# A change to a kernel

A Trainium2 kernel in raw Bass. Each change is traced through the code before it is run; then its result is given, and at the end why.

## The inputs

From the reference program:

~~~python
kernel_name = 'mk_conv_preact_d1_conv_nchw128_79d41f'
_drawn_inputs = setup_inputs
def setup_inputs(seed: int = 0):
    np.random.seed(seed)
    _w = jnp.asarray
    def _rec_inputs():
        import jax
        import jax.numpy as jnp
        _gk = jax.random.key(seed)
        x = -8.268e-05 + 0.9999 * jax.random.normal(jax.random.fold_in(_gk, 1), (8, 128, 224, 224), jnp.float32)
        return x
    x = _rec_inputs()
    def _L0_conv_setup():
        import jax, jax.numpy as jnp
        import numpy as np
        WS = 7
        NUM_HEADS = 4
        key = jax.random.key(seed)
        k1, k2, k3 = jax.random.split(key, 3)
        B, C, H, W = (8, 128, 224, 224)
        x = jax.random.normal(k1, (B, C, H, W), dtype=jnp.float32)
        w_qkv = jax.random.normal(k2, (3 * C, C), dtype=jnp.float32) * C ** (-0.5)
        w_proj = jax.random.normal(k3, (C, C), dtype=jnp.float32) * C ** (-0.5)
        return {'x': x, 'w_qkv': w_qkv, 'w_proj': w_proj}
    _L0_conv_all = _L0_conv_setup()
    _L0_conv_in = {k: v for k, v in _L0_conv_all.items() if k in ('w_qkv', 'w_proj', )}
    del _L0_conv_all
    return {
        "x": x,
        "L0_conv_w_qkv": _L0_conv_in["w_qkv"],
        "L0_conv_w_proj": _L0_conv_in["w_proj"],
    }
def setup_inputs(seed=0):
    import zlib
    import numpy as np
    out = dict(_drawn_inputs(seed))
    spreads = {}
    factors = {}
    for name, (base, spread) in spreads.items():
        noise = np.random.default_rng([zlib.crc32(name.encode()), seed]).standard_normal(out[name].shape)
        drawn = base * np.exp(spread * noise) if base else spread * noise
        out[name] = jnp.asarray(drawn.astype(out[name].dtype))
    for name, factor in factors.items():
        out[name] = (out[name] * factor).astype(out[name].dtype)
    return out
~~~

## The kernel

This version passes the check below. Lines that stand in the diff are not repeated here, as marked.

~~~python
import concourse.bass as bass
from concourse import mybir
from contextlib import ExitStack
def window_attention_groupnorm_kernel(nc, x, w_qkv_t, w_proj_t, group_mean, out):
    FP32 = mybir.dt.float32
    ALU = mybir.AluOpType
    ACT = mybir.ActivationFunctionType
    AX = mybir.AxisListType
    B, C, H, W = x.shape
    WS = 7
    N = WS * WS
    NH = 4
    HD = C // NH
    SCALE = HD ** -0.5
    EPS = 1e-5
    GP = 64
    P = 128
    assert C == P and H % WS == 0 and W % WS == 0
    STRIPS = H // WS
    STRIP = WS * W
# ... lines 21 to 44 stand in the diff
            return ctx.enter_context(nc.sbuf_tensor(name, shape, FP32))
        def pb(name, shape):
            return ctx.enter_context(nc.psum_tensor(name, shape, FP32))
        def sem(name):
# ... lines 49 to 100 stand in the diff
        s_s = sem("scores_ready")
        s_max = sem("max_ready")
        s_sub = sem("max_subtracted")
# ... lines 104 to 116 stand in the diff
        def wait_alone(eng, *waits):
# ... lines 118 to 412 stand in the diff
    from concourse.bass_utils import run_bass_kernel_spmd
    nc = bacc.Bacc("TRN2", target_bir_lowering=False, num_devices=1)
    arrays = {
        "x": np.ascontiguousarray(x),
        "w_qkv_t": np.ascontiguousarray(np.asarray(L0_conv_w_qkv).T),
        "w_proj_t": np.ascontiguousarray(np.asarray(L0_conv_w_proj).T),
        "group_mean": np.kron(np.eye(32, dtype=np.float32), np.full((4, 4), 0.25, np.float32)),
    }
    dt = mybir.dt.float32
    args = [nc.dram_tensor(n, a.shape, dt, kind="ExternalInput").ap() for n, a in arrays.items()]
    out = nc.dram_tensor("out", arrays["x"].shape, dt, kind="ExternalOutput").ap()
    window_attention_groupnorm_kernel(nc, *args, out)
    r = run_bass_kernel_spmd(nc, [arrays], core_ids=[0])
    return r.results[0]["out"]
~~~

## The check

Each version is built for the chip and then run in the instruction-level simulator with its race detector on. The run must end, and the outputs must be finite and agree with the reference within bounds. A version can fail by a data race, a semaphore race, a deadlock, NaN or inf, wrong values, a read of memory that it has not written, or a refusal by the build. The simulator fills memory that was never written with NaN and refuses most reads of bytes that still belong to an earlier tile.

## Change 1, to the kernel above

~~~diff
--- before.py
+++ after.py
@@ -21,24 +21,23 @@
     OCT = 8
     PAIRS = OCT // 2
     OPS = W // WS // OCT
-    OW = OCT * WS
     TOK = OCT * N
-    COLS = PAIRS * N
-    NSTRIP = B * STRIPS
-    NOCT = NSTRIP * OPS
     SLOTS = 2
     BODY = SLOTS * OPS
-    ITERS = NSTRIP // SLOTS
+    IPI = STRIPS // SLOTS
+    NOCT = B * STRIPS * OPS
     BANK = 512
-    RING = 4
-    SCH = 2 * STRIP
+    PAIR_COLS = BANK // 2
+    VRING = 4
+    SBUFS = 2
+    BN = 448
+    SCH = BODY * BN
     SN = H * W // SCH
-    SBUFS = 4
-    BN = 448
-    BNS = SCH // BN
+    LAST_STATS = IPI - 1
+    assert SN * SCH == H * W and SN < LAST_STATS + 1 and SN % SBUFS == 0
     x_strip = x.rearrange("b c (s r) w -> b c s (r w)", r=WS)
     out_strip = out.rearrange("b c (s r) w -> b c s (r w)", r=WS)
-    x_chunk = x.rearrange("b c (s r) w -> b c s (r w)", r=2 * WS)
+    x_chunk = x.rearrange("b c h w -> b c (h w)").rearrange("b c (n k) -> b c n k", k=SCH)
     ctx = ExitStack()
     with ctx:
         def sb(name, shape):
@@ -49,52 +48,54 @@
             return ctx.enter_context(nc.semaphore(name))
         w_qkv = sb("w_qkv", [P, 3 * C])
         w_proj = sb("w_proj", [P, C])
-        gmat = sb("gmat", [P, P])
+        group = sb("group", [P, P])
         x_stat = sb("x_stat", [P, SBUFS, SCH])
-        bn = sb("bn", [P, SN * BNS, 6])
+        bn = sb("bn", [P, SN * BODY, 6])
         mv = sb("mv", [P, 2])
-        mv_all = sb("mv_all", [P, 2, B])
-        gmean = sb("gmean", [P, B])
-        dev = sb("dev", [P, B])
-        dev2 = sb("dev2", [P, B])
-        spread = sb("spread", [P, B])
-        gvar = sb("gvar", [P, B])
-        minus_half = sb("minus_half", [P, B])
-        rstd = sb("rstd", [P, B])
-        gm_rstd = sb("gm_rstd", [P, B])
-        coef_all = sb("coef_all", [P, B, 2])
-        coef = sb("coef", [P, SLOTS, 2])
+        gmean = sb("gmean", [P, 1])
+        dev = sb("dev", [P, 1])
+        dev2 = sb("dev2", [P, 1])
+        spread = sb("spread", [P, 1])
+        gvar = sb("gvar", [P, 1])
+        minus_half = sb("minus_half", [P, 1])
+        gm_rstd = sb("gm_rstd", [P, 1])
+        coef_next = sb("coef_next", [P, 2])
+        coef = sb("coef", [P, 2])
         x_in = sb("x_in", [P, SLOTS, STRIP])
         x_out = sb("x_out", [P, SLOTS, STRIP])
         xn = sb("xn", [P, 2, OCT, GP])
-        qk = sb("qk", [P, 2, 2, OCT, GP])
-        v_sb = sb("v_sb", [P, RING, PAIRS, C])
-        att = sb("att", [P, RING, NH, COLS])
-        smax = sb("smax", [P, COLS])
-        half = sb("half", [P, 2, COLS])
-        den = sb("den", [P, 2, COLS])
-        lden = sb("lden", [P, COLS])
-        rden = sb("rden", [P, 2, COLS])
-        ao = sb("ao", [P, 2, OCT, N])
-        ps_all = pb("ps_all", [P, 8, BANK])
-        ps_s = ps_all[:, 0:4, 0:COLS]
-        VB, KB, QB, OB = 4, 5, 6, 7
+        keys = sb("keys", [P, 2, OCT, GP])
+        queries = sb("queries", [P, 2, OCT, NH, N])
+        values = sb("values", [P, VRING, PAIRS, C])
+        att = sb("att", [P, 2, PAIRS, NH, N])
+        smax = sb("smax", [P, PAIRS, N])
+        half = sb("half", [P, PAIRS, 2, N])
+        den = sb("den", [P, 2, PAIRS, N])
+        rden = sb("rden", [P, PAIRS, N])
+        attended = sb("attended", [P, 2, OCT, N])
+        ps_s = pb("ps_scores", [P, PAIRS, PAIR_COLS])
+        ps_v = pb("ps_v", [P, PAIRS, C])
+        ps_k = pb("ps_k", [P, BANK])
+        ps_q = pb("ps_q", [P, BANK])
+        ps_o = pb("ps_attended", [P, 2, BANK])
+        ps_p = pb("ps_projected", [P, BANK])
+        GCOL = BANK - 1
+        scores_ps = ps_s[:, :, 0:NH * N].rearrange("p a (h n) -> p a h n", h=NH)
         s_w = sem("weights_loaded")
         s_passed = sem("waits_passed")
-        s_xs = [sem(f"stat_loaded{i}") for i in range(SBUFS)]
+        s_pad = sem("pads_zeroed")
+        s_xs = [sem(f"stat_chunk_loaded{i}") for i in range(SBUFS)]
         s_bn = sem("bn_done")
-        s_agg = sem("bn_aggregated")
-        s_mv = sem("mean_var_kept")
-        s_gm = sem("group_mean_ready")
-        s_c = sem("coef_steps_dve")
-        s_gv = sem("group_var_ready")
-        s_cp = sem("coef_steps_pool")
-        s_pad = sem("pads_zeroed")
+        s_mv = sem("channel_stats_ready")
+        s_gm = sem("group_mean_in_psum")
+        s_c = sem("group_steps_done")
+        s_gv = sem("group_var_in_psum")
+        s_cp = sem("coef_steps_done")
         s_x = [sem(f"strip_loaded{i}") for i in range(SLOTS)]
         s_st = [sem(f"strip_stored{i}") for i in range(SLOTS)]
-        s_cc = sem("coef_chosen")
         s_xn = sem("normalised")
-        s_qk_ps = sem("qk_in_psum")
+        s_q_ps = sem("q_in_psum")
+        s_k_ps = sem("k_in_psum")
         s_v_ps = sem("v_in_psum")
         s_qk = sem("qk_copied")
         s_v = sem("v_copied")
@@ -104,13 +105,14 @@
         s_e = sem("exp_ready")
         s_half = sem("half_sums_ready")
         s_den = sem("denominator_ready")
-        s_ln = sem("log_ready")
         s_r = sem("reciprocal_ready")
         s_a = sem("weights_normalised")
         s_o_ps = sem("attended_in_psum")
         s_o = sem("attended_copied")
         s_p = sem("projected")
         s_res = sem("residual_added")
+        GROUP_STEPS = 5
+        COEF_STEPS = 4
         def need(eng, semaphore, value):
             if not isinstance(value, int) or value > 0:
                 eng.wait_ge(semaphore, value)
@@ -118,295 +120,340 @@
             for semaphore, value in waits:
                 need(eng, semaphore, value)
             eng.sem_inc(s_passed, 1)
-        def iterations(eng, body):
-            body(0)
-            with eng.Fori(1, ITERS - 1) as i:
-                body(i)
-            body(ITERS - 1)
         def octet_pixels(buffer, slot, o):
             part = buffer[:, slot, :].rearrange("p (r w c) -> p w r c", r=WS, c=WS)
             return part[:, o * OCT:(o + 1) * OCT, :, :]
+        def ahead(i, o, by):
+            return i + (o + by) // BODY, (o + by) % BODY
+        def number(i, o):
+            return i * BODY + o
         block = ctx.enter_context(nc.Block())
         @block.sync
         def _(sp):
+            def one(view, b, s):
+                if isinstance(b, int) and isinstance(s, int):
+                    return view[b, :, s, :]
+                pick = lambda v: slice(v, v + 1) if isinstance(v, int) else bass.ds(v, 1)
+                return view[pick(b), :, pick(s), :].rearrange("a c s w -> (a c s) w")
+            def load(b, s, slot):
+                sp.dma_start(x_in[:, slot, :], one(x_strip, b, s)).then_inc(s_x[slot], 16)
+            def stat_load(b, n, buf):
+                need(sp, s_bn, (b * SN + n - SBUFS + 1))
+                sp.dma_start(x_stat[:, buf, :], one(x_chunk, b, n)).then_inc(s_xs[buf], 16)
+            def iteration(b, j, next_strips):
+                for slot in range(SLOTS):
+                    sp.wait_ge(s_res, number(b * IPI + j, (slot + 1) * OPS))
+                    sp.dma_start(one(out_strip, b, j * SLOTS + slot),
+                                 x_out[:, slot, :]).then_inc(s_st[slot], 16)
+                    if next_strips:
+                        load(next_strips[0], next_strips[1] + slot, slot)
+            def image(b, last=False):
+                with sp.Fori(0, SN // SBUFS - 1) as turn:
+                    for k in range(SBUFS):
+                        j = turn * SBUFS + k
+                        iteration(b, j, (b, j * SLOTS + SLOTS))
+                        if not last:
+                            stat_load(b + 1, j + SBUFS, k)
+                for j in range(SN - SBUFS, IPI - 1):
+                    iteration(b, j, (b, j * SLOTS + SLOTS))
+                if not last:
+                    iteration(b, IPI - 1, (b + 1, 0))
+                else:
+                    iteration(b, IPI - 1, None)
             sp.dma_start(w_qkv[:, :], w_qkv_t).then_inc(s_w, 16)
             sp.dma_start(w_proj[:, :], w_proj_t).then_inc(s_w, 16)
-            sp.dma_start(gmat[:, :], group_mean).then_inc(s_w, 16)
-            def stat_load(b, n):
-                sp.dma_start(x_stat[:, n % SBUFS, :], x_chunk[b, :, n, :]
-                             if isinstance(b, int) else
-                             x_chunk[bass.ds(b, 1), :, n, :].rearrange("a c w -> (a c) w")
-                             ).then_inc(s_xs[n % SBUFS], 16)
+            sp.dma_start(group[:, :], group_mean).then_inc(s_w, 16)
             for n in range(SN):
-                if n >= SBUFS:
-                    sp.wait_ge(s_bn, n - SBUFS + 1)
-                stat_load(0, n)
-            with sp.Fori(1, B) as b:
-                for n in range(SN):
-                    sp.wait_ge(s_bn, b * SN + (n - SBUFS + 1))
-                    stat_load(b, n)
-            def at(view, s):
-                if isinstance(s, int):
-                    return view[s // STRIPS, :, s % STRIPS, :]
-                return view[bass.ds(s // STRIPS, 1), :, bass.ds(s % STRIPS, 1), :].rearrange(
-                    "a c s w -> (a c s) w")
-            def load(s, slot):
-                sp.dma_start(x_in[:, slot, :], at(x_strip, s)).then_inc(s_x[slot], 16)
-            def body(i):
-                for slot in range(SLOTS):
-                    s = i * SLOTS + slot
-                    sp.wait_ge(s_res, s * OPS + OPS)
-                    sp.dma_start(at(out_strip, s), x_out[:, slot, :]).then_inc(s_st[slot], 16)
-                    if not (isinstance(i, int) and i == ITERS - 1):
-                        load(s + SLOTS, slot)
+                stat_load(0, n, n % SBUFS)
             for slot in range(SLOTS):
-                load(slot, slot)
-            iterations(sp, body)
+                load(0, slot, slot)
+            for n in range(SBUFS):
+                stat_load(1, n, n)
+            image(0)
+            with sp.Fori(1, B - 1) as b:
+                for n in range(SBUFS):
+                    stat_load(b + 1, n, n)
+                image(b)
+            image(B - 1, last=True)
             for slot in range(SLOTS):
-                sp.wait_ge(s_st[slot], 16 * ITERS)
+                sp.wait_ge(s_st[slot], 16 * B * IPI)
         @block.gpsimd
         def _(pool):
             pool.memset(xn[:, :, :, :], 0.0).then_inc(s_pad, 1)
-            pool.memset(qk[:, :, :, :, :], 0.0).then_inc(s_pad, 1)
+            pool.memset(keys[:, :, :, :], 0.0).then_inc(s_pad, 1)
+            pool.memset(queries[:, :, :, :, :], 0.0).then_inc(s_pad, 1)
             pool.memset(minus_half[:, :], -0.5).then_inc(s_pad, 1)
-            pool.wait_ge(s_pad, 3)
-            pool.wait_ge(s_c, 5)
-            pool.tensor_tensor(rstd[:, :], gvar[:, :], minus_half[:, :], ALU.pow).then_inc(s_cp, 1)
-            pool.wait_ge(s_cp, 1)
-            pool.tensor_tensor(gm_rstd[:, :], gmean[:, :], rstd[:, :], ALU.mult).then_inc(s_cp, 1)
-            pool.tensor_copy(coef_all[:, :, 0], rstd[:, :]).then_inc(s_cp, 1)
-            pool.wait_ge(s_cp, 3)
-            pool.tensor_scalar(coef_all[:, :, 1], gm_rstd[:, :], -1.0, 0.0, ALU.mult,
-                               ALU.add).then_inc(s_cp, 1)
-            pool.wait_ge(s_cp, 4)
-            def choose_coef(i, slot):
-                s = i * SLOTS + slot
-                b = s // STRIPS
-                src = coef_all[:, b, :] if isinstance(b, int) else \
-                    coef_all[:, bass.ds(b, 1), :].rearrange("p a t -> p (a t)")
-                pool.tensor_copy(coef[:, slot, :], src).then_inc(s_cc, 1)
-                pool.wait_ge(s_cc, s + 1)
-            def normalise(i, o, slot_iter):
-                slot = o // OPS
-                if o % OPS == 0:
-                    choose_coef(i, slot)
-                    pool.wait_ge(s_x[slot], 16 * i + 16)
-                g = i * BODY + o
-                wait_alone(pool, (s_v_ps, g - 1))
+            pool.wait_ge(s_pad, 4)
+            def coefficients(b):
+                done = b * (COEF_STEPS + 1)
+                pool.wait_ge(s_c, b * GROUP_STEPS + GROUP_STEPS)
+                pool.tensor_tensor(coef_next[:, 0:1], gvar[:, :], minus_half[:, :],
+                                   ALU.pow).then_inc(s_cp, 1)
+                pool.wait_ge(s_cp, done + 1)
+                pool.tensor_tensor(gm_rstd[:, :], gmean[:, :], coef_next[:, 0:1],
+                                   ALU.mult).then_inc(s_cp, 1)
+                wait_alone(pool, (s_cp, done + 2))
+                pool.tensor_scalar(coef_next[:, 1:2], gm_rstd[:, :], -1.0, 0.0, ALU.mult,
+                                   ALU.add).then_inc(s_cp, 2)
+            def choose(b):
+                wait_alone(pool, (s_cp, b * (COEF_STEPS + 1) + COEF_STEPS))
+                pool.tensor_copy(coef[:, :], coef_next[:, :]).then_inc(s_cp, 1)
+                wait_alone(pool, (s_cp, b * (COEF_STEPS + 1) + COEF_STEPS + 1))
+            def normalise(i, o):
+                g = number(i, o)
+                wait_alone(pool, (s_x[o // OPS], 16 * i + 16), (s_v_ps, g - 1))
                 dst = xn[:, o % 2, :, 0:N].rearrange("p w (r c) -> p w r c", r=WS)
-                pool.tensor_scalar(dst, octet_pixels(x_in, slot, o % OPS), coef[:, slot, 0:1],
-                                   coef[:, slot, 1:2], ALU.mult, ALU.add).then_inc(s_xn, 1)
+                pool.tensor_scalar(dst, octet_pixels(x_in, o // OPS, o % OPS), coef[:, 0:1],
+                                   coef[:, 1:2], ALU.mult, ALU.add).then_inc(s_xn, 1)
             def sum_heads(i, o):
-                g = i * BODY + o
-                a = att[:, o % RING, :, :]
+                g = number(i, o)
+                a = att[:, o % 2, :, :, :]
                 pool.wait_ge(s_e, g + 1)
-                pool.tensor_tensor(half[:, :, :], a[:, 0:2, :], a[:, 2:4, :],
+                pool.tensor_tensor(half[:, :, :, :], a[:, :, 0:2, :], a[:, :, 2:4, :],
                                    ALU.add).then_inc(s_half, 1)
                 pool.wait_ge(s_half, g + 1)
-                pool.tensor_tensor(den[:, o % 2, :], half[:, 0, :], half[:, 1, :],
+                pool.tensor_tensor(den[:, o % 2, :, :], half[:, :, 0, :], half[:, :, 1, :],
                                    ALU.add).then_inc(s_den, 1)
-            def body(i):
+            def iteration(i, next_image=None, last=False):
                 for o in range(BODY):
-                    if not (isinstance(i, int) and i == ITERS - 1 and o >= BODY - 2):
-                        if o + 2 < BODY:
-                            normalise(i, o + 2, i)
-                        else:
-                            normalise(i + 1, o + 2 - BODY, i)
+                    ni, no = ahead(i, o, 2)
+                    if no == 0 and next_image is not None:
+                        choose(next_image)
+                    if not (last and o + 2 >= BODY):
+                        normalise(ni, no)
                     sum_heads(i, o)
-            normalise(0, 0, 0)
-            normalise(0, 1, 0)
-            iterations(pool, body)
+            coefficients(0)
+            choose(0)
+            normalise(0, 0)
+            normalise(0, 1)
+            def image(b, last=False):
+                with pool.Fori(0, LAST_STATS) as j:
+                    iteration(b * IPI + j)
+                if last:
+                    iteration(b * IPI + IPI - 1, last=True)
+                else:
+                    coefficients(b + 1)
+                    iteration(b * IPI + IPI - 1, next_image=b + 1)
+            with pool.Fori(0, B - 1) as b:
+                image(b)
+            image(B - 1, last=True)
         @block.scalar
         def _(act):
-            def copy_qkv(i, o):
-                g = i * BODY + o
-                act.wait_ge(s_qk_ps, g + 1)
-                src = ps_all[:, KB:QB + 1, 0:TOK].rearrange("p b (w n) -> p b w n", n=N)
-                act.activation(qk[:, o % 2, :, :, 0:N], src, ACT.Copy).then_inc(s_qk, 1)
-                act.wait_ge(s_v_ps, g + 1)
-                act.activation(v_sb[:, o % RING, :, :],
-                               ps_all[:, VB, :].rearrange("p (a c) -> p a c", a=PAIRS),
-                               ACT.Copy).then_inc(s_v, 1)
+            def copy_qk(i, o):
+                g = number(i, o)
+                act.wait_ge(s_q_ps, g + 1)
+                for h in range(NH):
+                    rows = slice(h * HD, (h + 1) * HD)
+                    act.activation(queries[rows, o % 2, :, h, :],
+                                   ps_q[rows, 0:TOK].rearrange("p (w n) -> p w n", n=N), ACT.Copy)
+                act.wait_ge(s_k_ps, g + 1)
+                act.activation(keys[:, o % 2, :, 0:N],
+                               ps_k[:, 0:TOK].rearrange("p (w n) -> p w n", n=N),
+                               ACT.Copy).then_inc(s_qk, 1)
+            def copy_v(i, o):
+                act.wait_ge(s_v_ps, number(i, o) + 1)
+                act.activation(values[:, o % VRING, :, :], ps_v[:, :, :], ACT.Copy).then_inc(s_v, 1)
             def exp(i, o):
-                g = i * BODY + o
-                a = att[:, o % RING, :, :]
-                act.wait_ge(s_sub, g + 1)
+                a = att[:, o % 2, :, :, :]
+                act.wait_ge(s_sub, number(i, o) + 1)
                 act.activation(a, a, ACT.Exp, scale=SCALE).then_inc(s_e, 1)
-            def reciprocal(i, o):
-                g = i * BODY + o
-                act.wait_ge(s_den, g + 1)
-                act.activation(lden[:, :], den[:, o % 2, :], ACT.Ln).then_inc(s_ln, 1)
-                act.wait_ge(s_ln, g + 1)
-                act.activation(rden[:, o % 2, :], lden[:, :], ACT.Exp, scale=-1.0).then_inc(s_r, 1)
             def copy_attended(i, o):
-                g = i * BODY + o
-                act.wait_ge(s_o_ps, g + 1)
-                src = ps_all[:, QB:OB + 1, 0:COLS].rearrange("p j (a n) -> p j a n", n=N)
-                dst = ao[:, o % 2, :, :].rearrange("p (a j) n -> p j a n", j=2)
+                act.wait_ge(s_o_ps, number(i, o) + 1)
+                src = ps_o[:, :, 0:PAIRS * N].rearrange("p j (a n) -> p j a n", n=N)
+                dst = attended[:, o % 2, :, :].rearrange("p (a j) n -> p j a n", j=2)
                 act.activation(dst, src, ACT.Copy).then_inc(s_o, 1)
-            def step(i, o, first=False, last=False):
-                if not last:
-                    copy_qkv(*((i, o + 1) if o + 1 < BODY else (i + 1, 0)))
-                before = (i, o - 1) if o else (i - 1, BODY - 1)
-                if not first:
-                    reciprocal(*before)
-                exp(i, o)
-                if not first:
-                    copy_attended(*before)
-            def body(i):
-                whole = isinstance(i, int)
+            def iteration(i, first=False, last=False):
                 for o in range(BODY):
-                    step(i, o, whole and i == 0 and o == 0, whole and i == ITERS - 1 and o == BODY - 1)
-            act.wait_ge(s_pad, 3)
-            copy_qkv(0, 0)
-            iterations(act, body)
-            reciprocal(ITERS - 1, BODY - 1)
-            copy_attended(ITERS - 1, BODY - 1)
+                    following = not (last and o == BODY - 1)
+                    if following:
+                        copy_qk(*ahead(i, o, 1))
+                    exp(i, o)
+                    if following:
+                        copy_v(*ahead(i, o, 1))
+                    if not (first and o == 0):
+                        copy_attended(*ahead(i, o, -1))
+            act.wait_ge(s_pad, 4)
+            copy_qk(0, 0)
+            copy_v(0, 0)
+            iteration(0, first=True)
+            with act.Fori(1, B * IPI - 1) as i:
+                iteration(i)
+            iteration(B * IPI - 1, last=True)
+            copy_attended(B * IPI - 1, BODY - 1)
         @block.tensor
         def _(pe):
-            pe.wait_ge(s_w, 48)
-            pe.wait_ge(s_mv, B)
-            pe.matmul(ps_all[:, 0, 0:B], gmat[:, :], mv_all[:, 0, :], start=True,
-                      stop=True).then_inc(s_gm, 1)
-            pe.wait_ge(s_c, 4)
-            pe.matmul(ps_all[:, 1, 0:B], gmat[:, :], spread[:, :], start=True,
-                      stop=True).then_inc(s_gv, 1)
-            pe.wait_ge(s_c, 5)
+            def group_means(b, projected):
+                wait_alone(pe, (s_mv, b + 1), (s_res, projected))
+                pe.matmul(ps_p[:, GCOL:GCOL + 1], group[:, :], mv[:, 0:1], start=True,
+                          stop=True).then_inc(s_gm, 1)
+                pe.wait_ge(s_c, b * GROUP_STEPS + GROUP_STEPS - 1)
+                pe.matmul(ps_p[:, GCOL:GCOL + 1], group[:, :], spread[:, :], start=True,
+                          stop=True).then_inc(s_gv, 1)
+                wait_alone(pe, (s_c, b * GROUP_STEPS + GROUP_STEPS))
             def project_qkv(i, o):
-                g = i * BODY + o
+                g = number(i, o)
                 tokens = xn[:, o % 2, :, 0:N]
                 pe.wait_ge(s_xn, g + 1)
-                need(pe, s_o, g - 2)
-                pe.matmul(ps_all[:, QB, 0:TOK], w_qkv[:, 0:C], tokens, start=True, stop=True)
-                need(pe, s_res, g - 3)
-                pe.matmul(ps_all[:, KB, 0:TOK], w_qkv[:, C:2 * C], tokens, start=True,
-                          stop=True).then_inc(s_qk_ps, 1)
+                need(pe, s_qk, g)
+                pe.matmul(ps_q[:, 0:TOK], w_qkv[:, 0:C], tokens, start=True,
+                          stop=True).then_inc(s_q_ps, 1)
+                pe.matmul(ps_k[:, 0:TOK], w_qkv[:, C:2 * C], tokens, start=True,
+                          stop=True).then_inc(s_k_ps, 1)
                 need(pe, s_v, g)
                 for a in range(PAIRS):
                     pair = xn[:, o % 2, 2 * a:2 * a + 2, :].rearrange("p j n -> p (j n)")
-                    mm = pe.matmul(ps_all[:, VB, a * C:(a + 1) * C], pair, w_qkv[:, 2 * C:3 * C],
+                    mm = pe.matmul(ps_v[:, a, :], pair, w_qkv[:, 2 * C:3 * C],
                                    start=True, stop=True)
                 mm.then_inc(s_v_ps, 1)
             def scores(i, o):
-                g = i * BODY + o
+                g = number(i, o)
                 pe.wait_ge(s_qk, g + 1)
                 need(pe, s_sub, g)
-                for a in range(PAIRS):
-                    for j in range(2):
-                        for h in range(NH):
-                            rows = slice(h * HD, (h + 1) * HD)
-                            mm = pe.matmul(ps_s[j * GP:(j + 1) * GP, h, a * N:(a + 1) * N],
-                                           qk[rows, o % 2, 0, 2 * a + j, :],
-                                           qk[rows, o % 2, 1, 2 * a + j, 0:N],
-                                           start=True, stop=True)
+                for w in range(OCT):
+                    a, j = w // 2, w % 2
+                    mm = pe.matmul(ps_s[j * GP:(j + 1) * GP, a, 0:NH * N],
+                                   keys[:, o % 2, w, :],
+                                   queries[:, o % 2, w, :, :].rearrange("p h n -> p (h n)"),
+                                   start=True, stop=True)
                 mm.then_inc(s_s, 1)
             def attend(i, o):
-                g = i * BODY + o
-                wait_alone(pe, (s_a, g + 1), (s_qk, NOCT if isinstance(g, int) and g == NOCT - 1 else g + 2),
-                           (s_o, g))
+                g = number(i, o)
+                wait_alone(pe, (s_a, g + 1), (s_o, g))
                 for a in range(PAIRS):
                     for h in range(NH):
                         for j in range(2):
                             rows = slice(j * GP, j * GP + N)
-                            mm = pe.matmul(ps_all[h * HD:(h + 1) * HD, OB if j else QB,
-                                                  a * N:(a + 1) * N],
-                                           v_sb[rows, o % RING, a, h * HD:(h + 1) * HD],
-                                           att[rows, o % RING, h, a * N:(a + 1) * N],
+                            mm = pe.matmul(ps_o[h * HD:(h + 1) * HD, j, a * N:(a + 1) * N],
+                                           values[rows, o % VRING, a, h * HD:(h + 1) * HD],
+                                           att[rows, o % 2, a, h, :],
                                            start=True, stop=True)
                 mm.then_inc(s_o_ps, 1)
             def project(i, o):
-                g = i * BODY + o
+                g = number(i, o)
                 pe.wait_ge(s_o, g + 1)
                 need(pe, s_res, g)
-                pe.matmul(ps_all[:, KB, 0:TOK], w_proj[:, :], ao[:, o % 2, :, :], start=True,
+                pe.matmul(ps_p[:, 0:TOK], w_proj[:, :], attended[:, o % 2, :, :], start=True,
                           stop=True).then_inc(s_p, 1)
-            def step(i, o, g=None):
-                scores(i, o)
-                if g != NOCT - 1:
-                    project_qkv(*((i, o + 1) if o + 1 < BODY else (i + 1, 0)))
-                before = (i, o - 1) if o else (i - 1, BODY - 1)
-                before2 = (i, o - 2) if o >= 2 else (i - 1, BODY + o - 2)
-                if g is None or g >= 2:
-                    if g == NOCT - 1:
-                        pass
-                    pe.wait_ge(s_qk, i * BODY + o + (1 if g == NOCT - 1 else 2))
-                    project(*before2)
-                if g is None or g >= 1:
-                    attend(*before)
-            def body(i):
+            def iteration(i, first=False, last=False):
                 for o in range(BODY):
-                    step(i, o, i * BODY + o if isinstance(i, int) else None)
-            pe.wait_ge(s_pad, 3)
+                    scores(i, o)
+                    if not (last and o == BODY - 1):
+                        project_qkv(*ahead(i, o, 1))
+                    if not (first and o < 2):
+                        project(*ahead(i, o, -2))
+                    if not (first and o < 1):
+                        attend(*ahead(i, o, -1))
+            def image(b, first=False, last=False):
+                if first:
+                    iteration(b * IPI, first=True)
+                with pe.Fori(1 if first else 0, LAST_STATS) as j:
+                    iteration(b * IPI + j)
+                if not last:
+                    group_means(b + 1, number(b * IPI + IPI - 1, -2))
+                iteration(b * IPI + IPI - 1, last=last)
+            pe.wait_ge(s_w, 48)
+            pe.wait_ge(s_pad, 4)
+            group_means(0, 0)
             project_qkv(0, 0)
-            iterations(pe, body)
-            project(ITERS - 1, BODY - 2)
-            attend(ITERS - 1, BODY - 1)
-            project(ITERS - 1, BODY - 1)
+            image(0, first=True)
+            with pe.Fori(1, B - 1) as b:
+                image(b)
+            image(B - 1, last=True)
+            project(B * IPI - 1, BODY - 2)
+            attend(B * IPI - 1, BODY - 1)
+            project(B * IPI - 1, BODY - 1)
         @block.vector
         def _(dve):
-            def statistics(b):
-                for n in range(SN):
-                    dve.wait_ge(s_xs[n % SBUFS], 16 * (b * (SN // SBUFS) + n // SBUFS + 1))
-                    for m in range(BNS):
-                        ins = dve.bn_stats(bn[:, n * BNS + m, :],
-                                           x_stat[:, n % SBUFS, m * BN:(m + 1) * BN])
+            def count(b, j, o, buf):
+                if o == 0:
+                    dve.wait_ge(s_xs[buf], 16 * (b * (SN // SBUFS) + 1) + (j - buf) * (16 // SBUFS))
+                if isinstance(j, int):
+                    dst = bn[:, j * BODY + o, :]
+                else:
+                    dst = bn[:, bass.ds(j * BODY + o, 1), :].rearrange("p a t -> p (a t)")
+                ins = dve.bn_stats(dst, x_stat[:, buf, o * BN:(o + 1) * BN])
+                if o == BODY - 1:
                     ins.then_inc(s_bn, 1)
+            def channel_stats(b):
                 wait_alone(dve, (s_bn, b * SN + SN))
-                dve.bn_aggr(mv[:, :], bn[:, :, :].rearrange("p a b -> p (a b)")).then_inc(s_agg, 1)
-                dve.wait_ge(s_agg, b + 1)
-                dst = mv_all[:, :, b:b + 1] if isinstance(b, int) else mv_all[:, :, bass.ds(b, 1)]
-                dve.tensor_copy(dst, mv[:, :].rearrange("p (t a) -> p t a", a=1)).then_inc(s_mv, 1)
-            statistics(0)
-            with dve.Fori(1, B) as b:
-                statistics(b)
-            dve.wait_ge(s_gm, 1)
-            dve.tensor_copy(gmean[:, :], ps_all[:, 0, 0:B]).then_inc(s_c, 1)
-            dve.wait_ge(s_c, 1)
-            dve.wait_ge(s_mv, B)
-            dve.tensor_tensor(dev[:, :], mv_all[:, 0, :], gmean[:, :], ALU.subtract).then_inc(s_c, 1)
-            dve.wait_ge(s_c, 2)
-            dve.tensor_tensor(dev2[:, :], dev[:, :], dev[:, :], ALU.mult).then_inc(s_c, 1)
-            dve.wait_ge(s_c, 3)
-            dve.tensor_tensor(spread[:, :], mv_all[:, 1, :], dev2[:, :], ALU.add).then_inc(s_c, 1)
-            dve.wait_ge(s_gv, 1)
-            dve.tensor_scalar(gvar[:, :], ps_all[:, 1, 0:B], EPS, None, ALU.add).then_inc(s_c, 1)
+                dve.bn_aggr(mv[:, :], bn[:, :, :].rearrange("p a t -> p (a t)")).then_inc(s_mv, 1)
+            def group_stats(b):
+                done = b * GROUP_STEPS
+                dve.wait_ge(s_gm, b + 1)
+                dve.wait_ge(s_mv, b + 1)
+                dve.tensor_copy(gmean[:, :], ps_p[:, GCOL:GCOL + 1]).then_inc(s_c, 1)
+                dve.wait_ge(s_c, done + 1)
+                dve.tensor_tensor(dev[:, :], mv[:, 0:1], gmean[:, :], ALU.subtract).then_inc(s_c, 1)
+                dve.wait_ge(s_c, done + 2)
+                dve.tensor_tensor(dev2[:, :], dev[:, :], dev[:, :], ALU.mult).then_inc(s_c, 1)
+                dve.wait_ge(s_c, done + 3)
+                dve.tensor_tensor(spread[:, :], mv[:, 1:2], dev2[:, :], ALU.add).then_inc(s_c, 1)
+                dve.wait_ge(s_gv, b + 1)
+                dve.tensor_scalar(gvar[:, :], ps_p[:, GCOL:GCOL + 1], EPS, None,
+                                  ALU.add).then_inc(s_c, 1)
             def subtract_max(i, o):
-                g = i * BODY + o
+                g = number(i, o)
                 dve.wait_ge(s_s, g + 1)
-                dve.tensor_reduce(smax[:, :], ps_s.rearrange("p h n -> p n h"), AX.X,
+                dve.tensor_reduce(smax[:, :, :], scores_ps.rearrange("p a h n -> p a n h"), AX.X,
                                   ALU.max).then_inc(s_max, 1)
                 dve.wait_ge(s_max, g + 1)
-                dve.tensor_tensor(att[:, o % RING, :, :], ps_s,
-                                  smax[:, :].unsqueeze(1).broadcast_to([P, NH, COLS]),
+                dve.tensor_tensor(att[:, o % 2, :, :, :], scores_ps,
+                                  smax[:, :, :].unsqueeze(2).broadcast_to([P, PAIRS, NH, N]),
                                   ALU.subtract).then_inc(s_sub, 1)
             def normalise_weights(i, o):
-                g = i * BODY + o
-                a = att[:, o % RING, :, :]
+                g = number(i, o)
+                a = att[:, o % 2, :, :, :]
+                dve.wait_ge(s_den, g + 1)
+                dve.reciprocal(rden[:, :, :], den[:, o % 2, :, :]).then_inc(s_r, 1)
                 dve.wait_ge(s_r, g + 1)
-                dve.tensor_tensor(a, a, rden[:, o % 2, :].unsqueeze(1).broadcast_to([P, NH, COLS]),
+                dve.tensor_tensor(a, a, rden[:, :, :].unsqueeze(2).broadcast_to([P, PAIRS, NH, N]),
                                   ALU.mult).then_inc(s_a, 1)
             def add_residual(i, o):
-                g = i * BODY + o
                 slot = o // OPS
                 if o % OPS == 0:
                     need(dve, s_st[slot], 16 * i)
-                dve.wait_ge(s_p, g + 1)
-                src = ps_all[:, KB, 0:TOK].rearrange("p (w r c) -> p w r c", w=OCT, c=WS)
+                dve.wait_ge(s_p, number(i, o) + 1)
+                src = ps_p[:, 0:TOK].rearrange("p (w r c) -> p w r c", w=OCT, c=WS)
                 dve.tensor_tensor(octet_pixels(x_out, slot, o % OPS), src,
                                   octet_pixels(x_in, slot, o % OPS), ALU.add).then_inc(s_res, 1)
-            def step(i, o, g=None):
-                subtract_max(i, o)
-                if g is None or g >= 1:
-                    normalise_weights(*((i, o - 1) if o else (i - 1, BODY - 1)))
-                if g is None or g >= 2:
-                    add_residual(*((i, o - 2) if o >= 2 else (i - 1, BODY + o - 2)))
-            def body(i):
+            def iteration(i, stats=None, first=False):
                 for o in range(BODY):
-                    step(i, o, i * BODY + o if isinstance(i, int) else None)
-            iterations(dve, body)
-            normalise_weights(ITERS - 1, BODY - 1)
-            add_residual(ITERS - 1, BODY - 2)
-            add_residual(ITERS - 1, BODY - 1)
+                    if not (first and o < 1):
+                        normalise_weights(*ahead(i, o, -1))
+                    subtract_max(i, o)
+                    if not (first and o < 2):
+                        add_residual(*ahead(i, o, -2))
+                    if stats:
+                        count(*stats[:2], o, stats[2])
+            def image(b, first=False, last=False):
+                start = 0
+                if first:
+                    for j in range(SBUFS):
+                        iteration(b * IPI + j, (b + 1, j, j), first=j == 0)
+                    start = SBUFS
+                with dve.Fori(start // SBUFS, SN // SBUFS) as turn:
+                    for k in range(SBUFS):
+                        j = turn * SBUFS + k
+                        iteration(b * IPI + j, None if last else (b + 1, j, k))
+                if not last:
+                    channel_stats(b + 1)
+                for j in range(SN, LAST_STATS):
+                    iteration(b * IPI + j)
+                if not last:
+                    group_stats(b + 1)
+                iteration(b * IPI + IPI - 1)
+            for j in range(SN):
+                for o in range(BODY):
+                    count(0, j, o, j % SBUFS)
+            channel_stats(0)
+            group_stats(0)
+            image(0, first=True)
+            with dve.Fori(1, B - 1) as b:
+                image(b)
+            image(B - 1, last=True)
+            normalise_weights(B * IPI - 1, BODY - 1)
+            add_residual(B * IPI - 1, BODY - 2)
+            add_residual(B * IPI - 1, BODY - 1)
 def kernel(x, L0_conv_w_qkv, L0_conv_w_proj):
     import numpy as np
     import concourse.bacc as bacc
~~~

### Trace

1. Hunks, in order.
   - Constants: IPI=16, BODY=8, NOCT=1024, SCH=8*448=3584, SN=50176/3584=14, SBUFS=2, LAST_STATS=15, and x_chunk re-cut.
   - Buffers: per-image statistics become [P,1]. `queries` is spread over heads, `att` has 2 buffers, `rden` has one, and PSUM is split into named tensors.
   - Semaphores: s_q_ps and s_k_ps replace s_qk_ps; s_agg, s_cc and s_ln go.
   - Sync: statistic loads of image b+1 run among the strips of image b.
   - Pool: `coefficients` and `choose` run per image.
   - ACT: the copies are split and the Ln/Exp reciprocal goes.
   - PE: block-diagonal scores and `group_means` per image.
   - DVE: `count` is interleaved, and it does the reciprocal.

2. Space and shapes. PSUM: ps_s 4*256*4 = 4 KiB (2 banks), ps_v 1, ps_k 1, ps_q 1, ps_o 2, ps_p 1, in total 8 banks. Scores write 196 columns at a*256, so no output crosses a bank. The largest SBUF buffer is x_stat, 28672 bytes; queries take 12544. SBUF is far from full. `bn` has 14*8 = 112 groups, the old 16*7.

3. Are the new scores the same numbers? `queries[rows, o % 2, :, h, :]` gets only the 32 rows of head h, and the rest stays zero from `pool.memset(queries...)`. A 128-row contraction then gives head h alone in columns h*49 on. `keys` pads 49..63 are zero from the memset, so all 64 output rows are written with finite values. ACT and PE wait for `s_pad` 4, and four memsets increment it. Max and sum still run over h, as before.

4. Statistic loads. Image 0: chunk n≥2 waits s_bn n-1. `stat_load(1, 0)` waits 14-1 = 13, the count of chunk 12, the last user of buffer 0; chunk 1 waits 14. In image b, turn 0..5 gives j=0..11 and loads n=2..13. Then j=12,13,14 and 15 run without a load. Strip loads reach j*2+2+slot = 31 at j=14, and then (b+1, 0..1).

5. `count` waits 16*(7b+1)+(j-buf)*8: for b=1, j=0 it is 128 (7 earlier loads plus one); j=2 gives 144; j=13 with buf 1 gives 224, exactly 14 loads of that buffer. DVE covers j=0,1 by hand and turns 1..6 in image 0, turns 0..6 later. `channel_stats(b+1)` waits (b+1)*14+14, which fits.

6. Can sync and DVE lock? Chunk j of the next image is loaded after the stores of iteration j-2, which need s_res 8(i-2)+8. That residual is made by DVE step 8(i-1)+1, before iteration i. No cycle. Strip loads: slot 1 of i+1 needs residual 8i+7 at DVE step 8i+9; Pool asks for it at step 8i+10. Closed.

7. Image boundary, i=16b+15. PE has issued projects up to 8i-3 and waits s_res 8i-2. DVE ends iteration 14 with `add_residual` of 8i-3, giving exactly 8i-2 (118 for b=0), before `group_stats`. Pool by then has normalised 8i+1 and summed 8i-1, which is all DVE needs. PE's mean matmul raises s_gm, DVE makes s_c 1 to 4, PE's variance matmul follows s_c 4, and DVE's gvar makes 5. Both matmuls and both reads of GCOL=511 share the bank of ps_p. Could a project collide there? The s_res wait precedes and `wait_alone(pe, (s_c, b * GROUP_STEPS + GROUP_STEPS))` follows, so no.

8. Coefficients. s_cp goes +1, +1, +2, then +1 by `choose`: five per image, matching done=5b and the waits at done+1, done+2, 5b+4, 5b+5. Is `.then_inc(s_cp, 2)` legal? The Trainium skill, in its overview, states that compute semaphores step by 1, which reads as the ordinary step for a compute engine; no printed line makes the builder reject 2. Only Pool increments it, so no wait has two possible sources. A residual doubt stays.

9. `choose` overwrites `coef` at o=6 just after normalise 8i+7 was issued at o=5. Is that write ordered after the read? Between them `sum_heads(i, 5)` waits for s_half of a later Pool instruction. The Trainium skill's GPSIMD page says each core works on its own 16 partitions and starts N+1 only when its share of N is done; `coef` is read and written on the same partition. The cross-core warning concerns other partitions. The new image's normalise waits for 5(b+1)+5. DVE's next gmean and gvar writes come after Pool's reads through s_cp, s_xn, PE and s_s.

10. Two-deep `att`. `subtract_max(g)` writes the buffer of g-2. It waits s_s g+1; scores(g) are issued after `attend(g-2)` of PE step g-1, and matmuls complete in program order by the TensorE page of the Trainium skill. Pool's reads of it ended before s_den, which DVE waited on.

11. Does `attend` still wait for `values`, now that its s_qk wait is gone? For octet g it runs after `project_qkv(g+1)`, which needs s_v g+1. The last octet, 1023, has no such call: its s_a 1024 follows s_e 1024, and ACT issues `copy_v(1023)` before `exp(1023)` on a strict FIFO whose increments fire on completion. Covered there too.

12. Other reuse. queries/keys for g+1 are written after s_q_ps g+2, whose matmul follows scores(g-1). The four query copies carry no increment; the keys copy after them on ACT does. ps_q and ps_k need s_qk g, ps_v needs s_v g, ps_o needs s_o g. `attended` of g follows s_o_ps g+1, after project(g-2). den is read by reciprocal(g-2) before the subtract that leads to s_e(g). Single `rden`: reciprocal(g) follows mult(g-1) on DVE, with `dve.wait_ge(s_max, g + 1)` of a later instruction between.

13. PE row tiles: `attend` uses rows 0..48 and 64..112, into ps_o bank j, so different row tiles never share a bank. The scores use all 128 rows and differ by column tile only. Access patterns have at most three free dimensions, as in the old residual add.

14. Steady order, step g: DVE normalises g-1, subtracts g, adds g-2; PE scores g, projects qkv g+1, projects g-2, attends g-1; ACT copies qk g+1, exp g, v g+1, attended g-1. Each wait points to something issued earlier. The ends match: s_st 16*128, and PE's last project(1022), attend(1023), project(1023).

15. Weighing: no failing place was followed to its end. The riskiest access is `choose` writing `coef` behind running normalises, closed by `pool.wait_ge(s_half, g + 1)` between. The increment by 2 is the other doubt. The forecast is that the version passes.

Verdict before the run: it passes the check (chance of passing: 77 in 100).

### Result

The version deadlocked.

~~~text
DeadlockException: Deadlock detected!
simulate(): machine quiescent with 10 timeline(s) still parked — deadlock:
  Core 0: DVE waits for SP, SP waits for DVE.
  The program has branches, so an instruction said to be still to come may never run.
  Core 0: DVE is stuck at I-6772 (FusedRegOps, just before kernel.py:374): stat_chunk_loaded0 (Sem103) is 224 and must be >= 240. SP I-234 (DMACopy, kernel.py:142) would add 16, but comes 6 instructions after I-216, where SP is stuck; 1 more instruction would add to it.
  Core 0: SP is stuck at I-216 (DMACopy, kernel.py:146): residual_added (Sem132) is 127 and must be >= 128. DVE I-5645 (TensorTensor, kernel.py:417) adds 1 on each pass of its loop, and DVE is stuck in that loop at I-6772; 65 more instructions would add to it.
  Core 0: PE is stuck at I-2881 (EventSemaphore, just before kernel.py:326): weights_normalised (Sem128) is 128 and must be >= 129. DVE I-5633 (TensorTensor, kernel.py:409) adds 1 on each pass of its loop, and DVE is stuck in that loop at I-6772; 64 more instructions would add to it.
  Core 0: PL is stuck at I-663 (Tensor
~~~

## Trying a fix

DVE waits for `stat_chunk_loaded0` 240, which is 16*(7*2+1): chunk 0 of image 2, first counted at o=0 of iteration 16. Only 14 loads of that buffer (224) are in. The change's `stat_load(b + 1, n, n)` stands after `image(0)`, whose `iteration(b, IPI - 1, (b + 1, 0))` makes SP wait for `residual_added` 128. DVE adds that residual at octet 129, iteration 16, o=1, behind the blocked count, so it stays at 127. Every later image start has the same cycle. The repair must issue chunks 0 and 1 before the preceding image's last iteration. Their buffers are free after the counts in iterations 12 and 13. Carrying that last iteration into the next loop pass does this without requesting statistics for a ninth image. PE's wait follows from DVE's; the message is cut at Pool.

~~~diff
--- before.py
+++ after.py
@@ -157,7 +157,5 @@
                 for j in range(SN - SBUFS, IPI - 1):
                     iteration(b, j, (b, j * SLOTS + SLOTS))
-                if not last:
-                    iteration(b, IPI - 1, (b + 1, 0))
-                else:
+                if last:
                     iteration(b, IPI - 1, None)
             sp.dma_start(w_qkv[:, :], w_qkv_t).then_inc(s_w, 16)
@@ -171,8 +169,10 @@
                 stat_load(1, n, n)
             image(0)
-            with sp.Fori(1, B - 1) as b:
+            with sp.Fori(0, B - 2) as b:
                 for n in range(SBUFS):
-                    stat_load(b + 1, n, n)
-                image(b)
+                    stat_load(b + 2, n, n)
+                iteration(b, IPI - 1, (b + 1, 0))
+                image(b + 1)
+            iteration(B - 2, IPI - 1, (B - 1, 0))
             image(B - 1, last=True)
             for slot in range(SLOTS):
~~~

For image 2, SP now issues chunks 0 and 1 after `residual_added` 120, reached at DVE octet 121, before the count at octet 128. Their `s_bn` waits are 27 and 28, reached by iteration 13. The loop loads images 2 to 7, and each image keeps 16 store iterations, so the final `s_st` count holds. No buffer is added. The remaining risk is an unseen fault in later images or at the last octets. Chance of passing: 85 in 100.

The patched version passed the check.

The run confirms that the loads placed before the preceding image's last iteration end the deadlock with right values; the patched version was not run on a chip. It cures the fault and gives up no part of the change. "Every later image start" is too wide: image 7 counts no statistics. "must issue" before that iteration is too strict: between its two slots, after the wait for 124, would also do. Chunk 1 could even stay where it was, since the residual it stands behind is added at octet 129 and its first count is at octet 136.

## Why change 1 failed

The rule comes from the code and the message: a queue cannot pass an unmet wait, so a load that a consumer awaits may not stand behind a wait for that consumer's own later work. Before the change SP issued all statistic loads ahead of any strip, and DVE counted them all before its first octet, so no such load stood behind a residual. A chip would hang as well, since neither wait can ever be met.

The trace in hindsight. Step 6 went wrong: "Chunk j of the next image is loaded after the stores of iteration j-2 ... No cycle." That fails for j=0 from image 2's statistics on: the load then stands after the stores of iteration i-1, whose s_res 8i is reached only at DVE step 8i+1, behind the count at step 8i. From image 2's statistics on, chunks 0 and 1 of image b+1 are loaded at the head of SP's loop body for image b, after all stores of image b-1 have been issued, and no step set that wait against DVE's order. For these two chunks, step 4 looked only at image 1's, the pair issued early, and step 5 worked `count` for b=1 (128, correct) but not for b=2.

Step 14's "Each wait points to something issued earlier" is therefore false; its list leaves out `count` and SP's loads.

Step 8's doubt about `.then_inc(s_cp, 2)` remains in the patched version. The simulator accepted it there, which settles nothing about a chip.

To carry over. When a load is interleaved across an outer-loop boundary, check the first chunks of the second trip separately: set what the issuing queue waits for just before that load against what the consumer has produced when it first waits for it.
